# A change to a kernel

A Trainium2 kernel in raw Bass. Each change is traced through the code before it is run; then its result is given, and at the end why.

## The inputs

From the reference program:

~~~python
kernel_name = 'mk_decoder_preln_d2_seqx_r8_f08f6e'
~~~

The reference program's inputs, by name, type and shape:

~~~text
x: float32 [8, 128, 128]
ctx_768: float32 [8, 77, 96]
L0_attn_Wq: float32 [128, 1024]
L0_attn_Wkv: float32 [128, 2048]
L0_attn_Wo: float32 [1024, 128]
L0_attn_bo: float32 [128]
L0_attn_rel_emb: float32 [32, 16]
L0_xattn_Wq: float32 [128, 128]
L0_xattn_bq: float32 [128]
L0_xattn_Wk: float32 [96, 128]
L0_xattn_bk: float32 [128]
L0_xattn_Wv: float32 [96, 128]
L0_xattn_bv: float32 [128]
L0_xattn_Wo: float32 [128, 128]
L0_xattn_bo: float32 [128]
L0_ffn_gate_w: float32 [16, 128]
L0_ffn_expert_bias: float32 [16]
L0_ffn_w_gate: float32 [16, 128, 128]
L0_ffn_w_up: float32 [16, 128, 128]
L0_ffn_w_down: float32 [16, 128, 128]
L0_ffn_shared_gate_w: float32 [128, 128]
L0_ffn_shared_up_w: float32 [128, 128]
L0_ffn_shared_down_w: float32 [128, 128]
L1_attn_Wqkv: float32 [128, 384]
L1_attn_bqkv: float32 [384]
L1_attn_Wout: float32 [128, 128]
L1_attn_bout: float32 [128]
L1_attn_gamma: float32 [128]
L1_attn_beta: float32 [128]
L1_attn_W1: float32 [128, 512]
L1_attn_b1: float32 [512]
L1_attn_W2: float32 [512, 128]
L1_attn_b2: float32 [128]
L1_xattn_Wq: float32 [128, 128]
L1_xattn_bq: float32 [128]
L1_xattn_Wk: float32 [96, 128]
L1_xattn_bk: float32 [128]
L1_xattn_Wv: float32 [96, 128]
L1_xattn_bv: float32 [128]
L1_xattn_Wo: float32 [128, 128]
L1_xattn_bo: float32 [128]
L1_ffn_Wg: float32 [128, 8]
L1_ffn_W1: float32 [8, 128, 512]
L1_ffn_b1: float32 [8, 512]
L1_ffn_W2: float32 [8, 512, 128]
L1_ffn_b2: float32 [8, 128]
~~~

## The kernel

This version passes the check below. Parts that the changes do not touch are left out, as marked.

~~~python
from contextlib import ExitStack
import numpy as np
import concourse.bass as bass
from concourse import mybir
F32 = mybir.dt.float32
BF16 = mybir.dt.bfloat16
F32R = mybir.dt.float32r
ALU = mybir.AluOpType
ACT = mybir.ActivationFunctionType
AX = mybir.AxisListType.X
P = 128
B = 8
T = B * P
PAIRS = B // 2
PT2 = 2 * P
H = 16
DH0 = 64
DH = P // H
NKV = 77
CKV = 96
# ... lines 21 to 30 left out
NG = 4
# ... lines 32 to 38 left out
def shape_constants():
    head = np.arange(P) // DH
    head_of = (head[:, None] == np.arange(H)[None, :]).astype(np.float32)
    own = np.zeros((P, H), np.float32)
    for _, rows, h0, nh in BLOCKS:
        at = 0
        for h in range(h0, h0 + nh):
            n = P // STRIDES[h]
            own[at:at + n, h] = 1.0
            at += n
        assert at == rows
    rel = np.arange(P - 1, -P, -1)
    n = -rel
    ret = (n < 0).astype(np.int32) * 16
    n = np.abs(n)
    large = 8 + (np.log(np.maximum(n, 1).astype(np.float32) / np.float32(8))
                 / np.float32(np.log(16.0)) * np.float32(8)).astype(np.int32)
    bucket = ret + np.where(n < 8, n, np.minimum(large, 15))
    hot = (np.arange(32)[:, None] == bucket[None, :]).astype(np.float32)
    hot = np.concatenate([hot, np.zeros((32, 1), np.float32)], 1)
    pick = np.zeros((CKV, E0, P), np.float32)
    for e in range(E0):
        pick[[e, 32 + e, 64 + e], e, :] = 1.0
    earlier = (np.arange(P)[:, None] < np.arange(P)[None, :]).astype(np.float32)
    rank = np.broadcast_to(np.arange(E1, 0, -1, dtype=np.float32), (P, E1))
    in_group = (head[:, None] % HG == np.arange(HG)[None, :]).astype(np.float32)
    wide = np.concatenate([np.eye(P, dtype=np.float32), earlier, head_of, own, rank, in_group], 1)
    return np.ascontiguousarray(wide), hot, pick.reshape(CKV, E0 * P)
def program(nc, a, out, scratch, spread0, kstack):
    ctx = ExitStack()
    def tools(stack, tag):
        def sb(name, shape, dt=F32):
            return stack.enter_context(nc.sbuf_tensor(f"{tag}{name}", shape, dt))
        def ps(name, shape=(P, 512), dt=F32):
            return stack.enter_context(nc.psum_tensor(f"{tag}{name}", list(shape), dt))
        def sem(name):
            return stack.enter_context(nc.semaphore(f"{tag}{name}"))
        return sb, ps, sem
    sb, _, gsem = tools(ctx, "")
    x_all = sb("x_all", [P, B, P])
    xn_all = sb("xn_all", [P, B, P])
    xnT_all = sb("xnT_all", [P, T])
    consts = sb("consts", [P, 2 * P + 2 * H + E1 + HG])
    ident = consts[:, 0:P]
    earlier_f = consts[:, P:2 * P]
    head_of = consts[:, 2 * P:2 * P + H]
    own = consts[:, 2 * P + H:2 * P + 2 * H]
    rank = consts[:, 2 * P + 2 * H:2 * P + 2 * H + E1]
# ... lines 87 to 97 stand in the diff
    ones = sb("ones", [P, P], BF16)
    gate_w = sb("gate_w", [P, E0])
    ebias = sb("ebias", [P, E0])
    wg = sb("wg", [P, E1])
# ... lines 102 to 111 left out
    stats = sb("stats", [P, B, 6])
    stats_done, mv_done, rstd_done, normed, turn_done, copied = (
        gsem(s) for s in ("ln_stats", "ln_mv", "ln_rstd", "ln_normed", "ln_turned", "ln_copied"))
    norms = [0]
# ... lines 116 to 122 stand in the diff
            half = slice(HB * h, HB * h + HB)
            for b in range(HB * h, HB * h + HB):
                dve.bn_stats(stats[:, b, :], x_all[:, b, :]).then_inc(stats_done, 1)
            for b in range(HB * h, HB * h + HB):
# ... lines 127 to 129 left out
            dve.tensor_scalar(var[:, half], mv[:, half, 1], LN_EPS, None, ALU.add).then_inc(mv_done, 1)
        for b in range(B):
            dve.wait_ge(rstd_done, 2 * n + b // HB + 1)
            dve.tensor_scalar(xn_all[:, b, :], x_all[:, b, :], mv[:, b, 0:1], rstd[:, b:b + 1],
                              ALU.subtract, ALU.mult).then_inc(normed, 1)
    def norm_gpsimd(pool, n):
        for h in range(2):
            half = slice(HB * h, HB * h + HB)
            pool.wait_ge(mv_done, (B + 2) * n + (HB + 1) * (h + 1))
            pool.tensor_tensor(rstd[:, half], var[:, half], eps_pow[:, half], ALU.pow).then_inc(rstd_done, 1)
    def norm_tensor(pe, n, turned, half=None):
        for b in range(B) if half is None else range(HB * half, HB * half + HB):
            pe.wait_ge(normed, B * n + b + 1)
            pe.transpose(turned[b // 4][:, P * (b % 4):P * (b % 4) + P], xn_all[:, b, :], ident).then_inc(turn_done, 1)
    def norm_scalar(act, n, turned, half=None):
        for j in range(2) if half is None else (half,):
            act.wait_ge(turn_done, B * n + 4 * j + 4)
            act.activation(xnT_all[:, 512 * j:512 * j + 512], turned[j], ACT.Copy).then_inc(copied, 1)
    def layer_norm(tag, loads=None):
        with ExitStack() as st:
            _, ps, _ = tools(st, tag)
            turned = [ps(f"turned{j}")[:, :] for j in range(2)]
# ... lines 152 to 165 left out
            def _(pe):
                norm_tensor(pe, n, turned)
            @block.scalar
            def _(act):
                norm_scalar(act, n, turned)
    def setup_and_bias(bias0, w0):
        wq, wkv, wo = w0
        with ExitStack() as st:
# ... lines 174 to 183 left out
            ctxT = sb("ctxT", [CKV, B * NKV])
            wk = sb("wk", [CKV, 2, P])
            wv = sb("wv", [CKV, 2 * P])
# ... lines 187 to 195 left out
            def _(sp):
# ... lines 197 to 208 left out
                sp.dma_start(wq[:, :], a["L0_attn_Wq"]).then_inc(ld_w, 16)
                sp.dma_start(wkv[:, :], a["L0_attn_Wkv"]).then_inc(ld_w, 16)
                sp.dma_start(wo[:, :, :], a["L0_attn_Wo"].rearrange("(c p) n -> p c n", p=P)).then_inc(ld_rest, 16)
                n = 1
# ... lines 213 to 218 stand in the diff
                    sp.dma_start(rows[:, k, :], a[name].rearrange("(o n) -> o n", o=1).to_broadcast([P, P])).then_inc(ld_rest, 16)
                    n += 1
                sp.wait_ge(ld_x, 16)
                assert n == REST_LOADS
            @block.scalar
            def _(act):
# ... lines 225 to 229 left out
                act.dma_start(cols[:, :], a["cols"]).then_inc(ld_ctx, 16)
# ... lines 231 to 233 left out
                for l in range(2):
                    for j in range(2):
                        act.wait_ge(k_mm, 2 * l + j + 1)
                        act.activation(ctx_kT[l][:, 4 * j:4 * j + 4, :], p_k[2 * l + j][:, 0:4 * NKV], ACT.Identity,
                                       bias=cols[:, 3 * l + 1:3 * l + 2]).then_inc(k_out, 1)
# ... lines 239 to 241 left out
                norm_scalar(act, 0, [k[:, :] for k in p_k[2:4]])
            @block.tensor
            def _(pe):
# ... lines 245 to 257 left out
                norm_tensor(pe, 0, [k[:, :] for k in p_k[2:4]])
            @block.vector
            def _(dve):
# ... lines 261 to 265 left out
                for c in range(PAIRS):
                    dve.wait_ge(v_mm, 2 * c + 2)
                    for l in range(2):
                        src = p_v[c % 2][:, :, P * l:P * l + P].rearrange("p b (h d) -> p b h d", d=DH)
                        dve.tensor_tensor(vx[l][:, 2 * c:2 * c + 2, :, 0:DH], src,
                                          free(bv[l][:, :], [[0, 2], [DH, H], [1, DH]]), ALU.add).then_inc(v_out, 1)
# ... lines 272 to 277 left out
    def attention0(bias0, w0, setup_sems):
        wq, wkv, wo = w0
        SC = float(DH0) ** -0.5
        G = 2 * H // NG
        with ExitStack() as st:
# ... lines 283 to 301 left out
            sbk = [ps(f"score{j}", (P, NG, P)) for j in range(2)]
            tb = [ps(f"turn{j}", (P, NG, P)) for j in range(2)]
            ob = [ps(f"pv{j}", (P, NG, P)) for j in range(2)]
# ... lines 305 to 320 left out
            def _(pe):
                pe.wait_ge(ld_w, 32)
                def body(i, last):
# ... lines 324 to 340 left out
                    if i is None:
# ... lines 342 to 344 left out
                        pe.wait_ge(ld_rest, 16 * REST_LOADS)
# ... lines 346 to 390 left out
                    for t in range(4):
# ... lines 392 to 396 left out
                        for c in range(4):
                            at = P * (4 * half + c)
# ... lines 399 to 408 left out
            def _(act):
                def body(i, last):
                    def fill_out(k):
# ... lines 412 to 414 left out
                        if what == 0:
                            if hg >= 2:
                                act.wait_ge(S["scores_done"], G * i + 2 * hg - 2)
                            for half in range(2):
                                at = slice(64 * half, 64 * half + 64)
# ... lines 420 to 428 left out
                    if i is None:
                        act.activation(xs[:, :], xnT_all[:, 0:PT2], ACT.Copy).then_inc(S["xs_ready"], 1)
# ... lines 431 to 464 left out
            def _(dve):
# ... lines 466 to 468 left out
                with dve.Fori(0, PAIRS, 1) as i:
                    for n in range(G + 2):
                        if n < G:
# ... lines 472 to 476 left out
                            dve.scalar_tensor_tensor(out=s[k][:, :, :], in0=sbk[k][:, :, :], scalar=SC,
                                                     in1=bias0[:, NG * hg:NG * hg + NG, :], op0=ALU.mult,
                                                     op1=ALU.add).then_inc(S["biased"], 1)
# ... lines 480 to 482 left out
                            dve.tensor_tensor(s[k][:, :, :], s[k][:, :, :], free(m[:, k, :], [[1, NG], [0, P]]),
                                              ALU.subtract).then_inc(S["shifted"], 1)
                        if n >= 2:
# ... lines 486 to 488 left out
                            dve.reciprocal(r[:, g % 2, :], ob[g % 2][:, :, DH0]).then_inc(S["recip_done"], 1)
# ... lines 490 to 497 left out
                    dve.tensor_tensor(y[:, :, :], ob[0][:, 0:2, :], free(bo_a0, [[0, 2], [1, P]]),
                                      ALU.add).then_inc(S["y_free"], 1)
                    dve.wait_ge(S["y_free"], i + 2)
                    xp = x_all[:, bass.ds(2 * i, 2), :]
                    dve.tensor_tensor(xp, xp, y[:, :, :], ALU.add).then_inc(x_done, 1)
            @block.sync
            def _(sp):
# ... lines 505 to 513 left out
                def store_part(l, part, which):
                    for g in range(4):
                        sp.dma_start(kstack[l, :, 32 * part:32 * part + 32, g, :].rearrange("b r k -> r b k"),
# ... lines 517 to 531 left out
            def _(pool):
                pool.memset(one[:, :], 1.0).then_inc(S["one_set"], 1)
                pool.wait_ge(S["one_set"], 1)
                for l in range(2):
# ... lines 536 to 541 left out
                    pool.tensor_tensor(k_lo[:, :], whole, k_hi[:, :].bitcast(F32), ALU.subtract).then_inc(S["k_split"], 1)
# ... lines 543 to 545 left out
                    for which, (src, done) in enumerate(((k_hi, "blk_hi_done"), (k_lo, "blk_lo_done"))):
                        for b in range(B):
                            pool.tensor_tensor(blk[which][:, b, :].rearrange("p (h k) -> p h k", h=HG),
                                               free(src[:, NKV * b:NKV * b + NKV].bitcast(F32), [[0, HG], [1, NKV]]),
# ... lines 550 to 556 left out
                for e in range(E0 + 1):
                    hi, lo = (k[:, e, :, :].rearrange("p k m -> p (k m)") for k in (we_hi, we_lo))
                    pool.wait_ge(S[f"landed{e % 2}"], 16 * (e // 2 + 1))
                    pool.tensor_tensor(hi, raw[e % 2][:, :], free(one[:, :], [[0, 3 * P]]), ALU.mult).then_inc(we_split, 1)
                    pool.wait_ge(we_split, 2 * e + 1)
                    pool.tensor_tensor(lo, raw[e % 2][:, :], hi.bitcast(F32), ALU.subtract).then_inc(we_split, 1)
    def cross_attention(l, loads=None):
        SC = float(DH) ** -0.5
        STEPS = 2 * B
        SLOTS = B + 2
        KEYS = 4
# ... lines 568 to 574 stand in the diff
            p = [sb(f"p{j}", [P, 2, HG, NKV]) for j in range(2)]
            pT = [sb(f"pT{j}", [NKV, 2, HG * P]) for j in range(2)]
            m = [sb(f"m{j}", [P, 2, HG]) for j in range(2)]
            oS = [sb(f"oS{j}", [P, 4 * P]) for j in range(2)]
# ... lines 579 to 581 left out
            sbk = [ps(f"score{j}", (P, 2, 512)) for j in range(2)]
            tb = ps("turn", (P, 2, 512))
            ob = ps("pv", (P, 4 * P))
            bk = ps("back", (P, 4 * P))
            back = bk[:, :].rearrange("p (h c) -> p h c", c=32)
            norms[0] += 1
            norm = norms[0]
            turned = [tb[:, j, :] for j in range(2)]
            SPARE = HG * NKV
# ... lines 591 to 605 stand in the diff
            block = st.enter_context(nc.Block())
            def batch_at(n, lag):
                b, odd = divmod(n - lag, 2)
# ... lines 609 to 630 stand in the diff
                for b in range(KEYS, B):
                    sp.wait_ge(S["scores_done"], since["scores_done"] + 2 * (b - KEYS) + 2)
# ... lines 633 to 647 stand in the diff
                        if n >= STEPS:
                            pe.wait_ge(S["shifted"], since["shifted"] + STEPS)
                        else:
                            pe.wait_ge(S[bank_read], since[bank_read] + n - 1)
                        if b >= 1:
                            pe.wait_ge(S["x_out"], since["x_out"] + b)
                        pe.matmul(sbk[n % 2][:, 0, SPARE:SPARE + P], oT[b % 2][:, :], wox[l][:, :], start=True,
                                  stop=True).then_inc(S["y_done"], 1)
                    if n < STEPS:
                        b = n // 2
                        if n >= 2:
# ... lines 659 to 667 stand in the diff
                                           ks[b % KEYS][:, g, :], start=True, stop=True)
                        mm.then_inc(S["scores_done"], 1)
                    k, odd = divmod(n - 6, 2)
                    if not odd and 0 <= k < SLOTS:
                        if k < B:
                            pe.wait_ge(S["normed"], since["normed"] + k + 1)
                            mm = pe.transpose(bk[:, 0:P], o[k % 2][:, :], ident)
                        else:
                            pe.wait_ge(S["oT_out"], since["oT_out"] + B)
                            pe.wait_ge(S["xT_out"], since["xT_out"] + k - 2)
                        if k >= 2:
                            pe.wait_ge(S["xn_done"], since["xn_done"] + k - 1)
                            mm = pe.transpose(bk[:, P:2 * P], xn_all[:, k - 2, :], ident)
                        mm.then_inc(S["slot_done"], 1)
                    k = n - 2
                    if 0 <= k < STEPS:
# ... lines 684 to 687 left out
                        for u in range(2):
                            hg = 2 * (k % 2) + u
                            for j in range(HG):
                                mm = pe.matmul(ob[32 * j:32 * j + VW, P * hg:P * hg + P], vx[l][:, b, HG * hg + j, :],
# ... lines 692 to 703 left out
                    if b is not None:
# ... lines 705 to 707 left out
                        if b >= 3:
                            pe.wait_ge(S["xT_out"], since["xT_out"] + b - 2)
                        for hg in range(4):
                            mm = pe.transpose(bk[:, P * hg:P * hg + P], oS[b % 2][:, P * hg:P * hg + P], ident)
                        mm.then_inc(S["back_done"], 1)
# ... lines 713 to 722 stand in the diff
                    if not odd and 0 <= k < SLOTS:
                        act.wait_ge(S["slot_done"], since["slot_done"] + k + 1)
                        if k < B:
                            if k >= 2:
                                act.wait_ge(S["y_done"], since["y_done"] + k - 1)
                            act.activation(oT[k % 2][:, :], bk[:, 0:P], ACT.Copy).then_inc(S["oT_out"], 1)
                        if k >= 2:
                            act.activation(xnT_all[:, P * (k - 2):P * (k - 1)], bk[:, P:2 * P],
                                           ACT.Copy).then_inc(S["xT_out"], 1)
                    b = batch_at(n, 3)
                    if b is not None:
# ... lines 734 to 736 left out
                        act.activation(oS[b % 2][:, :], ob[:, :], ACT.Copy).then_inc(S["o_out"], 1)
# ... lines 738 to 746 left out
                            act.wait_ge(S["turn_done"], since["turn_done"] + n - 1)
                        act.activation(p[n % 2][:, :, :, :], s[n % 2][:, :, :, :], ACT.Exp,
                                       scale=SC).then_inc(S["exp_done"], 1)
# ... lines 750 to 763 stand in the diff
                        if n >= 2:
                            dve.wait_ge(S["exp_done"], since["exp_done"] + n - 1)
                        if l == 0:
# ... lines 767 to 771 left out
                    if b is not None:
                        dve.wait_ge(S["y_done"], since["y_done"] + b + 1)
                        dve.wait_ge(S["with_bias"], since["with_bias"] + 1)
                        dve.tensor_tensor(x_all[:, b, :], sbk[n % 2][:, 0, SPARE:SPARE + P], x_all[:, b, :],
                                          ALU.add).then_inc(S["x_out"], 1)
# ... lines 777 to 780 left out
                    if n < STEPS:
# ... lines 782 to 785 left out
                        else:
                            dve.wait_ge(S["max_done"], since["max_done"] + n + 1)
                            dve.tensor_tensor(s[n % 2][:, :, :, :], scores(n), maxima,
                                              ALU.subtract).then_inc(S["shifted"], 1)
                    if b is not None:
# ... lines 791 to 793 left out
                        dve.tensor_scalar(var[:, b:b + 1], mv[:, b, 1:2], LN_EPS, None,
                                          ALU.add).then_inc(S["var_done"], 1)
# ... lines 796 to 805 left out
            def _(pool):
                norm_gpsimd(pool, norm)
                pool.wait_ge(normed, B * (norm + 1))
                pool.tensor_tensor(x_all[:, :, :], x_all[:, :, :], free(bo, [[0, B], [1, P]]),
                                   ALU.add).then_inc(S["with_bias"], 1)
                for n in range(2 * B + 8):
                    maxima = free(m[n % 2][:, 0, 0:1], [[HG, 2], [1, HG], [0, NKV]])
                    if l == 0 and n < STEPS:
                        pool.wait_ge(S["max_done"], since["max_done"] + n + 1)
                        pool.tensor_tensor(s[n % 2][:, :, :, :], s[n % 2][:, :, :, :], maxima,
                                           ALU.subtract).then_inc(S["shifted"], 1)
                    b = batch_at(n, 8)
                    if b is not None:
# ... lines 819 to 822 left out
                        pool.tensor_scalar(xn_all[:, b, :], x_all[:, b, :], mv[:, b, 0:1], rstd[:, b:b + 1],
                                           ALU.subtract, ALU.mult).then_inc(S["xn_done"], 1)
# ... lines 825 to 845 left out
def split_weights(dve, comb, experts, parts, rest, split, before=0):
    left, n = comb, before
    for k in range(3):
        part = parts[:, :, 32 * k:32 * k + experts]
        dve.tensor_copy(part, left).then_inc(split, 1)
        n += 1
        dve.wait_ge(split, n)
        if k < 2:
            dve.tensor_tensor(rest[:, :, 0:experts], left, part, ALU.subtract).then_inc(split, 1)
# ... lines 855 to 857 left out
def mixture0(nc, tools, spread, x_all, xnT_all, consts, tables, w_hi, w_lo, w_split):
    ident = consts[:, 0:P]
    _, _, _, _, gate_w, ebias, _, _, _, routing = tables
    HALF = T // 2
    HB = B // 2
# ... lines 863 to 869 left out
    with ExitStack() as st:
        sb, ps, sem = tools(st, "e0_")
# ... lines 872 to 888 left out
        S = {n: sem(n) for n in names} | routing
# ... lines 890 to 893 left out
        def _(sp):
            for half in range(2):
                part = slice(HALF * half, HALF * half + HALF)
                sp.wait_ge(S["wT_ready"], half + 1)
                sp.dma_start(spread[:, part], wT[:, part]).then_inc(S["spread_out"], 16)
                sp.wait_ge(S["spread_out"], 16 * (half + 1))
                for u in range(N):
# ... lines 901 to 906 left out
                    sp.dma_start(c[k % NC][:, :], spread[e:e + 1, part].to_broadcast([P, HALF])).then_inc(
# ... lines 908 to 962 left out
        def _(act):
# ... lines 964 to 968 left out
            def combine_out(half):
                part = slice(HALF * half, HALF * half + HALF)
                act.wait_ge(S["wT_turned"], half + 1)
                act.activation(wT[:, part], rb[0:E0, :], ACT.Copy).then_inc(S["wT_ready"], 1)
# ... lines 973 to 977 left out
            for half in range(2):
                part = slice(HALF * half, HALF * half + HALF)
                act.activation(x_hi[:, part], xnT_all[:, part], ACT.Copy).then_inc(S["x_hi_done"], 1)
# ... lines 981 to 1006 left out
        def _(dve):
            for half in range(2):
                part = slice(HALF * half, HALF * half + HALF)
                dve.wait_ge(S["x_hi_done"], half + 1)
                dve.tensor_tensor(x_lo[:, part], xnT_all[:, part], x_hi[:, part].bitcast(F32),
                                  ALU.subtract).then_inc(S["x_lo_done"], 1)
# ... lines 1013 to 1018 left out
            def route(half):
                mine = range(HB * half, HB * half + HB)
                at = slice(HB * half, HB * half + HB)
# ... lines 1022 to 1042 left out
            def low_part(u):
# ... lines 1044 to 1046 left out
                dve.tensor_tensor(h_lo[u % 2][:, :], h[u % 2][:, :], h_hi[u % 2][:, :].bitcast(F32),
                                  ALU.subtract).then_inc(S["lo_done"], 1)
            def add_out(half):
                dve.wait_ge(S["turn_done"], half + 1)
                xp = x_all[:, HB * half:HB * half + HB, :]
                dve.tensor_tensor(xp, rb[:, :].rearrange("p (b d) -> p b d", d=P), xp, ALU.add).then_inc(S["added"], 1)
# ... lines 1053 to 1062 left out
def attention1(nc, a, tools, layer_norm, x_all, xn_all, xnT_all, consts, rows, cols, eps_pow):
# ... lines 1064 to 1069 left out
    SPLIT = 512
# ... lines 1071 to 1080 left out
    HB = B // 2
# ... lines 1082 to 1086 left out
    with ExitStack() as top:
        sb, _, top_sem = tools(top, "a1_")
# ... lines 1089 to 1094 left out
        qs = [sb(f"qs{j}", [P, P]) for j in range(2)]
# ... lines 1096 to 1121 left out
        with ExitStack() as st:
            _, ps, sem = tools(st, "b1_")
            sbk = [ps(f"score{j}") for j in range(4)]
            tb = [ps(f"turn{j}", (P, 4, P)) for j in range(2)]
            pv = [ps(f"pv{j}") for j in range(2)]
            ob = [k[:, 0:H * (DH + 1)].rearrange("p (h d) -> p h d", h=H) for k in pv]
# ... lines 1128 to 1141 left out
            def _(pe):
# ... lines 1143 to 1155 left out
                def body(i, first, steps):
                    last = isinstance(i, int) and i == PAIRS
                    for n in steps:
# ... lines 1159 to 1171 left out
                        if here(first, last, k):
# ... lines 1173 to 1178 left out
                            for j, (col, n_rows, _, _) in enumerate(GBLOCKS[g]):
                                at = col - SPLIT * g
# ... lines 1181 to 1219 left out
            def _(act):
                act.preload_act_table(ACT.Exp)
                for h in range(2):
# ... lines 1223 to 1226 left out
                    for k, j in enumerate((1, 0)):
                        act.wait_ge(S["qk_done"], 2 * h + k + 1)
                        act.activation((q, kk)[j][:, HT * h:HT * h + HT], sbk[2 * h + j][:, :], ACT.Identity,
                                       bias=cols[:, 6 + j:7 + j]).then_inc(S["qk_out"], 1)
# ... lines 1231 to 1260 left out
                for h in range(2):
                    act.wait_ge(S["oT_done"], HB * (h + 1))
                    act.activation(oT[:, HT * h:HT * h + HT], sbk[h][:, :], ACT.Identity,
                                   bias=cols[:, 8:9]).then_inc(S["oT_out"], 1)
                for h in range(2):
# ... lines 1266 to 1268 left out
                    for f in range(NF):
                        act.wait_ge(S["up_done"], NF * h + f + 1)
                        act.activation(rl[:, f, HT * h:HT * h + HT], sbk[f][:, :], ACT.Relu,
                                       bias=cols[:, 9 + f:10 + f]).then_inc(S["relu_done"], 1)
            @block.gpsimd
            def _(pool):
                pool.wait_ge(S["qk_out"], 4)
                with pool.Fori(0, B, 1) as b:
                    for h0, nh, stride, col in CLASSES:
                        keys = P // stride
# ... lines 1279 to 1287 left out
            def _(dve):
# ... lines 1289 to 1292 left out
                for h in range(2):
                    dve.wait_ge(S["v_done"], h + 1)
                    for r0, r1, h0, h1 in ((0, P, 0, 10), (0, 64, 10, 14), (64, 80, 14, 16)):
                        src = tb[h][r0:r1, :, DH * h0:DH * h1].rearrange("p b (h d) -> p b h d", d=DH)
# ... lines 1297 to 1299 left out
                def body(i, first, steps):
                    last = isinstance(i, int) and i == PAIRS
                    for n in steps:
                        if not last:
# ... lines 1304 to 1306 left out
                            for h0, nh, stride, col in GROUPS[g]:
                                keys, c0 = P // stride, col - SPLIT * g
# ... lines 1309 to 1313 left out
                            for k, (h0, nh, stride, col) in enumerate(GROUPS[g]):
                                keys, c0 = P // stride, col - SPLIT * g
# ... lines 1316 to 1321 left out
                        if g == 1 and here(first, last, b):
                            dve.wait_ge(S["pv_done"], NGP * i + 2 * b + 2)
                            dve.reciprocal(r[:, b % 2, :], ob[b % 2][:, :, DH]).then_inc(S["recip_done"], 1)
# ... lines 1325 to 1337 left out
                def norm(k, h):
# ... lines 1339 to 1341 left out
                    dve.tensor_scalar(var[:, HB * h:HB * h + HB], mv[:, HB * h:HB * h + HB, 1], LN_EPS, None,
                                      ALU.add).then_inc(S["var_ready"], 1)
# ... lines 1344 to 1353 left out
                for h in range(2):
                    norm(h, h)
                    dve.tensor_tensor(hs[h], ys[h], free(beta, [[0, HB], [1, P]]), ALU.add).then_inc(S["h_ready"], 1)
# ... lines 1357 to 1364 left out
def mixture1(nc, a, tools, cross_attention, x_all, xn_all, xnT_all, consts, tables):
    ident = consts[:, 0:P]
    rank = consts[:, 2 * P + 2 * H:2 * P + 2 * H + E1]
    pick, ident_bf, earlier, ones, _, _, wg, b2, x_done, routing = tables
    NF = FF // P
    with ExitStack() as top:
        sb, _, top_sem = tools(top, "m1_")
# ... lines 1372 to 1384 left out
        landed = [top_sem(f"landed{j}") for j in range(2)]
        b1_landed = [top_sem(f"b1_landed{j}") for j in range(2)]
        def load(sp, j, e):
            sp.dma_start(w1[j][:, :], a["L1_ffn_W1"][bass.ds(e, 1), :, :].rearrange(
                "o p m -> (o p) m")).then_inc(landed[j], 16)
            sp.dma_start(w2[j][:, :, :], a["L1_ffn_W2"][bass.ds(e, 1), :, :].rearrange(
                "o (f p) d -> (o p) f d", p=P)).then_inc(landed[j], 16)
# ... lines 1392 to 1399 left out
        HALF = T // 2
        with ExitStack() as st:
# ... lines 1402 to 1414 left out
            turned = cb[0][0:CKV, :].bitcast(BF16)
# ... lines 1416 to 1430 left out
            def _(pe):
# ... lines 1432 to 1435 left out
                def hidden(u, k, j, lot, first=False):
                    half = k % 2
                    part = slice(HALF * half, HALF * half + HALF)
                    if half == 0:
                        pe.wait_ge(S["w1_split"], 2 * (2 * lot + j + 1))
                    for f in range(NF):
                        if not first or k >= 1:
                            pe.wait_ge(S["gelu_done"], NF * (u - 1) + f + 1)
                        product(hb[f][:, :], w1_hi[j][:, P * f:P * f + P], w1_lo[j][:, P * f:P * f + P],
                                x_hi[:, part], x_lo[:, part]).then_inc(S["h_done"], 1)
# ... lines 1446 to 1508 left out
            def _(act):
                def gelus(u, k, j, lot, first=False):
# ... lines 1511 to 1517 left out
                    for f in range(NF + 1):
                        if f < NF:
                            act.wait_ge(S["h_done"], NF * u + f + 1)
                            act.activation(h[half][f], hb[f][:, :], ACT.Gelu,
                                           bias=b1[j][:, f:f + 1]).then_inc(S["gelu_done"], 1)
# ... lines 1523 to 1532 left out
                for k in range(2):
                    part = slice(HALF * k, HALF * k + HALF)
                    act.activation(x_hi[:, part], xnT_all[:, part], ACT.Copy).then_inc(S["x_hi_done"], 1)
# ... lines 1536 to 1541 left out
                act.activation(wT[:, :], turned, ACT.Copy).then_inc(S["wT_ready"], 1)
# ... lines 1543 to 1551 left out
            def _(pool):
# ... lines 1553 to 1556 left out
                def split(hi, lo, full, done, count):
                    pool.tensor_tensor(hi, full, free(one[:, :], [[0, FF]]), ALU.mult).then_inc(done, 1)
                    pool.wait_ge(done, 2 * count + 1)
                    pool.tensor_tensor(lo, full, hi.bitcast(F32), ALU.subtract).then_inc(done, 1)
                def split_expert(e, j, lot, first):
                    pool.wait_ge(landed[j], 32 * (lot + 1))
# ... lines 1563 to 1574 left out
            def _(dve):
                for k in range(2):
                    part = slice(HALF * k, HALF * k + HALF)
                    dve.wait_ge(S["x_hi_done"], k + 3)
                    dve.tensor_tensor(x_lo[:, part], xnT_all[:, part], x_hi[:, part].bitcast(F32),
                                      ALU.subtract).then_inc(S["x_lo_done"], 1)
# ... lines 1581 to 1599 left out
                dve.tensor_tensor(gates[:, :, :], logits[:, :, :], each(v1), ALU.subtract).then_inc(S["exp_ready"], 1)
# ... lines 1601 to 1626 left out
                done(dve.tensor_tensor(comb[:, :, :], comb[:, :, :], t2[:, :, :], ALU.add))
# ... lines 1628 to 1630 left out
                def unit(u, half, bias):
                    dve.wait_ge(S["y_done"], u + 1)
                    dve.wait_ge(S["c_out"], u + 1)
                    dve.scalar_tensor_tensor(out=t[half][:, :], in0=yb[half][:, :], scalar=bias, in1=cs[half][:, :],
                                             op0=ALU.add, op1=ALU.mult).then_inc(S["scaled"], 1)
                    dve.wait_ge(S["scaled"], u + 1)
                    dve.tensor_tensor(acc[:, half, :], acc[:, half, :], t[half][:, :], ALU.add).then_inc(S["added"], 1)
                def low_parts(u, half, first=False):
                    if not first:
                        dve.wait_ge(S["y_done"], u - 1)
                    for f in range(NF):
                        dve.wait_ge(S["hi_done"], NF * u + f + 1)
                        dve.tensor_tensor(h_lo[half][f][:, :], h[half][f], h_hi[half][f][:, :].bitcast(F32),
                                          ALU.subtract).then_inc(S["lo_done"], 1)
# ... lines 1645 to 1652 left out
                for half in range(2):
                    dve.wait_ge(S["turn_done"], half + 1)
                    xp = x_all[:, 4 * half:4 * half + 4, :]
                    dve.tensor_tensor(xp, hb[half][:, :].rearrange("p (b d) -> p b d", d=P), xp,
                                      ALU.add).then_inc(x_done, 1)
_PLAIN = ["x", "L0_attn_Wq", "L0_attn_Wkv", "L0_attn_Wo", "L0_attn_bo", "L0_attn_rel_emb", "L0_xattn_Wq",
# ... lines 1659 to 1662 left out
def kernel(**inputs):
    import concourse.bacc as _bacc
    from concourse.bass_utils import run_bass_kernel_spmd as _run
    g = {k: np.asarray(v) for k, v in inputs.items()}
    arrays = {n: np.ascontiguousarray(g[n]) for n in _PLAIN}
    arrays["ctxT"] = np.ascontiguousarray(g["ctx_768"].transpose(2, 0, 1).reshape(CKV, B * NKV))
    arrays["gate_wT"] = np.ascontiguousarray(g["L0_ffn_gate_w"].T)
    w = [np.concatenate([g["L0_ffn_" + n], g["L0_ffn_shared_" + s][None]]) for n, s in
         (("w_gate", "gate_w"), ("w_up", "up_w"), ("w_down", "down_w"))]
    arrays["experts0"] = np.ascontiguousarray(np.stack([x.transpose(0, 2, 1) for x in w], 2))
# ... lines 1673 to 1680 stand in the diff
         for n, v in arrays.items()}
    out = nc.dram_tensor("out_0", (B, P, P), F32, kind="ExternalOutput").ap()
    scratch = nc.dram_tensor("scratch", (H, 2 * P), F32, kind="Internal").ap()
    spread0 = nc.dram_tensor("spread0", (E0, T), F32, kind="Internal").ap()
    kstack = nc.dram_tensor("kstack", (2, B, CKV, 4, HG * NKV), F32, kind="Internal").ap()
    program(nc, a, out, scratch, spread0, kstack)
    r = _run(nc, [{"in_" + n: v for n, v in arrays.items()}], core_ids=[0])
    return r.results[0]["out_0"]
~~~

## The check

Each version is built for the chip and then run in the instruction-level simulator with its race detector on. The run must end, and the outputs must be finite and agree with the reference within bounds. A version can fail by a data race, a semaphore race, a deadlock, NaN or inf, wrong values, a read of memory that it has not written, or a refusal by the build. The simulator fills memory that was never written with NaN and refuses most reads of bytes that still belong to an earlier tile. The race detector takes semaphore waits and drains, with what follows from them, as order. Queue order serves between TensorE's matmuls and transposes, except in the row-tile case below; on another engine it does not order a compute instruction's write after an earlier compute instruction's read, whatever the distance. It also counts as data races, when nothing orders them, two engines on one PSUM bank and 32-partition quadrant, reads included; two matmuls from different row tiles of one tiling mode into one bank and quadrant; and two Pool instructions in which different Q7 cores both read or both write the same 16 partitions, the cores being counted from each operand's start partition. A wait on an engine's compute instruction covers its earlier compute instructions. Most reads of SBUF or PSUM bytes last written under another tensor's name are refused, padding included.

## Change 1, to the kernel above

~~~diff
--- before.py
+++ after.py
@@ -87,11 +87,12 @@
     head_in_group = consts[:, 2 * P + 2 * H + E1:]
     rows = sb("rows", [P, 8, P])
     bo_a0, bo_x0, bout_a1, b2_a1, gamma, beta, bo_x1 = (rows[:, k, :] for k in range(7))
-    cols = sb("cols", [P, 16])
+    cols = sb("cols", [P, 24])
     ctx_kT = [sb(f"ctx_kT{l}", [P, B, NKV]) for l in range(2)]
     vx = [sb(f"vx{l}", [NKV, B, H, VW]) for l in range(2)]
     wqx = [sb(f"wqx{l}", [P, P]) for l in range(2)]
     wox = [sb(f"wox{l}", [P, P]) for l in range(2)]
+    wq_three = [sb(f"wq_three{l}", [P, 4, CKV]) for l in range(2)]
     pick = sb("pick", [CKV, E0, P], BF16)
     ident_bf = sb("ident_bf", [P, P], BF16)
     earlier = sb("earlier", [P, P], BF16)
@@ -116,7 +117,7 @@
     xsem = {}
     ld_w = gsem("ld_w")
     ld_rest = gsem("ld_rest")
-    REST_LOADS = 12
+    REST_LOADS = 14
     HB = B // 2
     def norm_vector(dve, n):
         for h in range(2):
@@ -213,6 +214,8 @@
                 for l, tag in ((0, "L0_xattn_"), (1, "L1_xattn_")):
                     sp.dma_start(wqx[l][:, :], a[tag + "Wq"]).then_inc(ld_rest, 16)
                     sp.dma_start(wox[l][:, :], a[tag + "Wo"]).then_inc(ld_rest, 16)
+                    sp.dma_start(wq_three[l][:, :, :].rearrange("p g m -> p (g m)"), a[f"wq_three{l}"]).then_inc(ld_rest, 16)
+                    n += 1
                     n += 2
                 for k, name in enumerate(("L0_attn_bo", "L0_xattn_bo", "L1_attn_bout", "L1_attn_b2", "L1_attn_gamma",
                                           "L1_attn_beta", "L1_xattn_bo")):
@@ -568,7 +571,8 @@
         bo = (bo_x0, bo_x1)[l]
         with ExitStack() as st:
             sb, ps, sem = tools(st, f"x{l}_")
-            q_hi, q_lo = (sb(n, [P, T], F32R) for n in ("q_hi", "q_lo"))
+            LATER = T - PT2
+            q_hi, q_lo = (sb(n, [P, LATER], F32R) for n in ("q_hi", "q_lo"))
             qs = sb("qs", [CKV, 4, T], F32R)
             ks = [sb(f"ks{j}", [CKV, 4, HG * NKV], F32R) for j in range(KEYS)]
             s = [sb(f"s{j}", [P, 2, HG, NKV]) for j in range(2)]
@@ -591,15 +595,16 @@
             names = ("q_done", "q_out", "scores_done", "scores_read", "max_done", "shifted", "exp_done", "turn_done",
                      "turned_out", "pv_done", "o_out", "back_done", "recip_done", "normed", "slot_done", "oT_out",
                      "y_done", "with_bias", "x_out", "stats_done", "aggr_done", "var_done", "rstd_done", "xn_done",
-                     "xT_out", "pv_zeroed", "q_hi_out", "q_lo_out") + tuple(
-                         f"qs_landed{j}" for j in range(4)) + tuple(f"ks_landed{j}" for j in range(KEYS))
+                     "xT_out", "pv_zeroed", "q_hi_out", "q_lo_out", "first_done", "first_hi", "first_lo") + tuple(
+                         f"qs_landed{j}" for j in range(2)) + tuple(f"ks_landed{j}" for j in range(KEYS))
             if not xsem:
                 xsem.update({n: gsem("x_" + n) for n in names})
             S = xsem
             one_layer = {"q_done": 2, "q_hi_out": 2, "q_lo_out": 2, "with_bias": 1, "pv_zeroed": 1, "slot_done": SLOTS}
             one_layer |= {n: STEPS for n in ("scores_done", "scores_read", "max_done", "shifted", "exp_done",
                                              "turn_done", "turned_out", "pv_done")}
-            one_layer |= {f"qs_landed{j}": 16 * 6 for j in range(4)}
+            one_layer |= {n: 4 for n in ("first_done", "first_hi", "first_lo")}
+            one_layer |= {f"qs_landed{j}": 16 * 12 for j in range(2)}
             one_layer |= {f"ks_landed{j}": 16 * (B // KEYS) for j in range(KEYS)}
             since = {n: l * one_layer.get(n, B) for n in names}
             bank_read = "scores_read" if l == 0 else "shifted"
@@ -609,22 +614,29 @@
                 return b if not odd and 0 <= b < B else None
             def scores(n):
                 return sbk[n % 2][:, :, 0:HG * NKV].rearrange("p u (h k) -> p u h k", h=HG)
+            def later_part(j):
+                at = slice(0, PT2) if j == 0 else slice(PT2, LATER)
+                return at, slice(at.start + PT2, at.stop + PT2)
+            def first_bank(g):
+                return sbk[g // 2][0:CKV, g % 2, 0:PT2]
+            def later_bank(j):
+                return bk[:, 0:PT2] if j == 0 else ob[:, :]
             @block.sync
             def _(sp):
                 def keys(b):
                     sp.dma_start(ks[b % KEYS][:, :, :].bitcast(F32), kstack[l, b]).then_inc(S[f"ks_landed{b % KEYS}"], 16)
                 keys(0)
+                keys(1)
                 for j in range(2):
-                    half = slice(512 * j, 512 * j + 512)
-                    for pair in range(2):
-                        landed = S[f"qs_landed{2 * j + pair}"]
-                        for part, (src, out) in enumerate(((q_hi, "q_hi_out"), (q_hi, "q_hi_out"), (q_lo, "q_lo_out"))):
-                            sp.wait_ge(S[out], since[out] + j + 1)
-                            for g in (2 * pair, 2 * pair + 1):
-                                sp.dma_start(qs[32 * part:32 * part + 32, g, half].bitcast(F32),
-                                             src[32 * g:32 * g + 32, half].bitcast(F32)).then_inc(landed, 16)
+                    at, to = later_part(j)
+                    landed = S[f"qs_landed{j}"]
+                    for part, (src, out) in enumerate(((q_hi, "q_hi_out"), (q_hi, "q_hi_out"), (q_lo, "q_lo_out"))):
+                        sp.wait_ge(S[out], since[out] + j + 1)
+                        for g in range(4):
+                            sp.dma_start(qs[32 * part:32 * part + 32, g, to].bitcast(F32),
+                                         src[32 * g:32 * g + 32, at].bitcast(F32)).then_inc(landed, 16)
                     if j == 0:
-                        for b in range(1, KEYS):
+                        for b in range(2, KEYS):
                             keys(b)
                 if loads is not None:
                     loads(sp)
@@ -633,15 +645,32 @@
                     keys(b)
             @block.tensor
             def _(pe):
-                for j in range(2):
-                    norm_tensor(pe, norm, turned, half=j)
-                    pe.wait_ge(copied, 2 * norm + j + 1)
-                    pe.matmul(sbk[j][:, 0, :], wqx[l][:, :], xnT_all[:, 512 * j:512 * j + 512], start=True,
+                def first(g):
+                    pe.matmul(first_bank(g), wq_three[l][:, g, :], xnT_all[:, 0:PT2], start=True,
+                              stop=True).then_inc(S["first_done"], 1)
+                def later(j):
+                    _, to = later_part(j)
+                    pe.matmul(later_bank(j), wqx[l][:, :], xnT_all[:, to], start=True,
                               stop=True).then_inc(S["q_done"], 1)
-                pe.wait_ge(S["q_hi_out"], since["q_hi_out"] + 2)
-                pe.wait_ge(S["q_lo_out"], since["q_lo_out"] + 2)
-                pe.wait_ge(S["pv_zeroed"], since["pv_zeroed"] + 1)
+                norm_tensor(pe, norm, turned, half=0)
+                pe.wait_ge(copied, 2 * norm + 1)
+                first(0)
+                first(1)
+                norm_tensor(pe, norm, turned, half=1)
                 for n in range(2 * SLOTS + 5):
+                    if n == 1:
+                        first(2)
+                        first(3)
+                        later(0)
+                        pe.wait_ge(copied, 2 * norm + 2)
+                        later(1)
+                    if n == 2:
+                        pe.wait_ge(S["pv_zeroed"], since["pv_zeroed"] + 1)
+                    if n < 2:
+                        pe.wait_ge(S["first_lo"], since["first_lo"] + 2 * n + 2)
+                    if n in (4, 8):
+                        landed = f"qs_landed{n // 4 - 1}"
+                        pe.wait_ge(S[landed], since[landed] + 16 * 12)
                     b = batch_at(n, 7)
                     if b is not None:
                         pe.wait_ge(S["oT_out"], since["oT_out"] + b + 1)
@@ -659,9 +688,6 @@
                             pe.wait_ge(S[bank_read], since[bank_read] + n - 1)
                         if n % 2 == 0:
                             pe.wait_ge(S[f"ks_landed{b % KEYS}"], since[f"ks_landed{b % KEYS}"] + 16 * (b // KEYS + 1))
-                        if b % 4 == 0:
-                            landed = f"qs_landed{2 * (b // 4) + n % 2}"
-                            pe.wait_ge(S[landed], since[landed] + 16 * 6)
                         for u in range(2):
                             g = 2 * (n % 2) + u
                             mm = pe.matmul(sbk[n % 2][:, u, 0:HG * NKV], qs[:, g, P * b:P * b + P],
@@ -713,10 +739,20 @@
             @block.scalar
             def _(act):
                 act.preload_act_table(ACT.Exp)
+                def first_high(g):
+                    act.wait_ge(S["first_done"], since["first_done"] + g + 1)
+                    act.activation(qs[:, g, 0:PT2], first_bank(g), ACT.Identity,
+                                   bias=cols[0:CKV, 16 + 4 * l + g:17 + 4 * l + g]).then_inc(S["first_hi"], 1)
+                norm_scalar(act, norm, turned, half=0)
+                first_high(0)
+                first_high(1)
+                norm_scalar(act, norm, turned, half=1)
+                first_high(2)
+                first_high(3)
                 for j in range(2):
-                    norm_scalar(act, norm, turned, half=j)
+                    at, _ = later_part(j)
                     act.wait_ge(S["q_done"], since["q_done"] + j + 1)
-                    act.activation(q_hi[:, 512 * j:512 * j + 512], sbk[j][:, 0, :], ACT.Identity,
+                    act.activation(q_hi[:, at], later_bank(j), ACT.Identity,
                                    bias=cols[:, 3 * l:3 * l + 1]).then_inc(S["q_hi_out"], 1)
                 for n in range(2 * SLOTS + 5):
                     k, odd = divmod(n - 6, 2)
@@ -750,14 +786,29 @@
             @block.vector
             def _(dve):
                 norm_vector(dve, norm)
-                dve.memset(ob[:, :], 0.0).then_inc(S["pv_zeroed"], 1)
-                for j in range(2):
-                    half = slice(512 * j, 512 * j + 512)
+                def first_low(g):
+                    low = slice(64, CKV)
+                    dve.wait_ge(S["first_hi"], since["first_hi"] + g + 1)
+                    dve.scalar_tensor_tensor(out=qs[low, g, 0:PT2], in0=first_bank(g)[low, :],
+                                             scalar=cols[low, 16 + 4 * l + g:17 + 4 * l + g],
+                                             in1=qs[low, g, 0:PT2].bitcast(F32), op0=ALU.add,
+                                             op1=ALU.subtract).then_inc(S["first_lo"], 1)
+                def later_low(j):
+                    at, _ = later_part(j)
                     dve.wait_ge(S["q_hi_out"], since["q_hi_out"] + j + 1)
-                    dve.scalar_tensor_tensor(out=q_lo[:, half], in0=sbk[j][:, 0, :], scalar=cols[:, 3 * l:3 * l + 1],
-                                             in1=q_hi[:, half].bitcast(F32), op0=ALU.add,
+                    dve.scalar_tensor_tensor(out=q_lo[:, at], in0=later_bank(j), scalar=cols[:, 3 * l:3 * l + 1],
+                                             in1=q_hi[:, at].bitcast(F32), op0=ALU.add,
                                              op1=ALU.subtract).then_inc(S["q_lo_out"], 1)
+                first_low(0)
+                first_low(1)
                 for n in range(2 * B + 8):
+                    if n == 1:
+                        first_low(2)
+                        first_low(3)
+                        for j in range(2):
+                            later_low(j)
+                        dve.wait_ge(S["q_lo_out"], since["q_lo_out"] + 2)
+                        dve.memset(ob[:, :], 0.0).then_inc(S["pv_zeroed"], 1)
                     maxima = free(m[n % 2][:, 0, 0:1], [[HG, 2], [1, HG], [0, NKV]])
                     if n < STEPS:
                         dve.wait_ge(S["scores_done"], since["scores_done"] + n + 1)
@@ -1673,8 +1724,14 @@
     arrays["b1_1"] = np.ascontiguousarray(g["L1_ffn_b1"].reshape(E1, FF // P, P).transpose(0, 2, 1))
     names = ("L0_xattn_bq", "L0_xattn_bk", "L0_xattn_bv", "L1_xattn_bq", "L1_xattn_bk", "L1_xattn_bv")
     pad = np.zeros((3, P), np.float32)
+    three = np.zeros((8, P), np.float32)
+    for l, n in enumerate(("L0_xattn_bq", "L1_xattn_bq")):
+        three[4 * l:4 * l + 4, 0:CKV] = np.tile(g[n].reshape(4, 1, 32), (1, 3, 1)).reshape(4, CKV)
     arrays["cols"] = np.ascontiguousarray(np.concatenate(
-        [np.stack([g[n] for n in names]), g["L1_attn_bqkv"].reshape(3, P), g["L1_attn_b1"].reshape(4, P), pad]).T)
+        [np.stack([g[n] for n in names]), g["L1_attn_bqkv"].reshape(3, P), g["L1_attn_b1"].reshape(4, P), pad, three]).T)
+    for l in range(2):
+        wq = g[f"L{l}_xattn_Wq"].reshape(P, 4, 1, 32)
+        arrays[f"wq_three{l}"] = np.ascontiguousarray(np.tile(wq, (1, 1, 3, 1)).reshape(P, 4 * CKV))
     arrays["consts"], arrays["hot"], arrays["pick"] = shape_constants()
     nc = _bacc.Bacc("TRN2", target_bir_lowering=False, num_devices=1)
     a = {n: nc.dram_tensor("in_" + n, v.shape, mybir.dt.from_np(v.dtype), kind="ExternalInput").ap()
~~~

### Trace

1. The hunks, in order.
- `cols` grows to `[P, 24]`.
- New `wq_three[l]`, `[P, 4, CKV]` fp32.
- `REST_LOADS` goes from 12 to 14.
- One more DMA per layer on `ld_rest`, with `n += 1`.
- `q_hi` and `q_lo` shrink to `[P, LATER]`, LATER = 1024 − 256 = 768.
- New semaphores `first_done`, `first_hi`, `first_lo`, 4 per layer; `qs_landed` becomes two semaphores of 16·12.
- Helpers: `first_bank(g)` is `sbk[g // 2][0:96, g % 2, 0:256]`; `later_bank` is `bk[:, 0:256]` or `ob[:, :]`.
- SP: `keys(1)` moves early; the `qs` DMAs fill columns 256:512 and 512:1024.
- TensorE: `first(0)`, `first(1)` before the loop; `first(2)`, `first(3)`, `later(0)`, `later(1)` at n = 1; new waits; the waits on `q_hi_out` and `q_lo_out` are removed.
- TensorE: the old `qs_landed` wait is removed.
- ScalarE: `first_high(g)` writes `qs[:, g, 0:256]`; `q_hi` is read from `later_bank(j)`.
- VectorE: `first_low`, `later_low`; the memset of `ob` moves to n = 1.
- Host: `three` and the `wq_three` arrays.

2. Load counts. `n` starts at 1, gains 3 per layer (6) and 7 from the rows: 14, equal to `REST_LOADS`. The printed `pe.wait_ge(ld_rest, 16 * REST_LOADS)` follows the constant, so `wq_three` lands before TensorE leaves `attention0`. The host `cols` has 6 + 3 + 4 + 3 + 8 = 24 columns, and `16 + 4 * l + g` runs 16 to 23. SBUF gains 2 · 1536 + 32 bytes per partition and loses 2 · 1024 inside the cross attention; the total cannot be formed from the printed lines.

3. Per-layer semaphore totals. `first_done`, `first_hi` and `first_lo` each get 4 increments. `qs_landed{j}` gets 3 parts × 4 groups = 12 DMAs, 192, and TensorE waits for the full `16 * 12`, so no partial count meets it. `q_done`, `q_hi_out`, `q_lo_out` stay at 2. The `since` values for l = 1 agree.

4. Operand legality. `first(g)` has K = 128, M = 96, N = 256 fp32, inside one bank, from partition 0. `later(1)` writes 512 fp32 columns, exactly the bank `ob`. `first_low` takes `in0` from PSUM at partitions 64:96, and `in1`, `scalar` and `out` from SBUF at 64:96; all SBUF inputs start at partition 64, and only one tensor input is in PSUM. `qs` is written as F32R by `activation` and `scalar_tensor_tensor`, the dtype and opcodes used before for `q_hi` and `q_lo`. No printed operand breaks a rule.

5. Values. Column p of `wq_three[l][:, g, :]` is `Wq[:, 32g + p % 32]`, and `three` repeats the bias the same way. `first_high` writes the rounded q on 96 partitions; `first_low` replaces partitions 64:96 with (q + bias) − hi. That is the hi, hi, lo layout of the DMAs. `later_part(0)` gives at 0:256, to 256:512; `later_part(1)` gives at 256:768, to 512:1024. Batches 0 and 1 use columns 0:256, batches 2 and 3 start at n = 4, batches 4 to 7 at n = 8, which matches `if n in (4, 8)`.

6. Trip n = 0 on TensorE. `first(0)` and `first(1)` write both banks of `sbk[0]` after `copied >= 2 * norm + 1`, covering `xnT_all[:, 0:256]`. ScalarE reads bank g after `first_done >= g + 1`, while TensorE writes a different bank. VectorE reads it after `first_hi >= g + 1`, so the two readers are serial. The scores of n = 0 overwrite `sbk[0]` and read `qs[:, 0:2]` after `first_lo >= 2`, which closes both hazards.

7. Trip n = 1. `first(2)` and `first(3)` write `sbk[1]`; the scores follow `first_lo >= 4`. Could this cycle? VectorE reaches `first_low(2)` after its n = 0 work, which needs `scores_done >= 1`, already issued. ScalarE reaches `first_high(2)` after `norm_scalar(half=1)`, which needs `turn_done` from transposes issued before the loop. SP issues `keys(0)` and `keys(1)` before any wait, and of SP's loads n = 2 needs only `ks_landed1`. `keys(2)` follows the j = 0 DMAs, which need `q_lo_out >= 1`, produced in VectorE trip 1. VectorE trip 0 also holds left-out lines; the printed ones form no cycle.

8. Is `ob` safe? `later(1)` writes it after `copied >= 2 * norm + 2`; ScalarE reads after `q_done >= 2`; VectorE reads after `q_hi_out >= 2`. The memset follows `dve.wait_ge(S["q_lo_out"], since + 2)`, which orders the write after VectorE's own read and, through `q_hi_out`, after ScalarE's. TensorE waits `pv_zeroed` at n = 2, ahead of the first PV matmul, at k = n − 2 = 0.

9. Is `bk` safe without the removed `q_lo_out` wait? Its readers are ScalarE (`q_hi_out` 1) and `later_low(0)`. TensorE next writes `bk` at n = 6 in the slot transposes, or in the back transposes, whose lag is left out. These need PV results and so come after n = 2. `pv_zeroed` follows `q_lo_out >= 2`, which covers `later_low(0)` and the ScalarE read before it. The hazard ends at that wait.

10. Is `tb` safe? `turned[1]` is written before the loop, and ScalarE's read of it ends at `copied` 2·norm + 2, which TensorE waits for at n = 1. The probability transposes into `tb` are left out; they depend on `exp_done`, which ScalarE raises after both copies.

11. Do accumulation bits in `ob` matter? `later(1)` with `start=True` leaves the bits set on all columns, and the Trainium skill, "PSUM — Partial Sum Buffer", states that a VectorE memset changes no bit and that zero is the one seed safe either way. The start flag of the PV matmul is left out. With it or without it, the first round writes onto zeros, and rows outside `32 * j:32 * j + VW` stay zero. Later rounds see bits left by the PV matmuls themselves.

12. Freshness of reads. `first_bank(g)` is read only at 0:96 × 0:256, exactly what `first(g)` wrote under `sbk`. `bk[:, 0:256]` and all of `ob` are written under their own names first. The `y` matmul at `SPARE` = `HG * NKV` in `sbk` begins at n = 7, long after the `first_lo` waits. Engine writes to `qs[:, g, 0:256]` and DMA writes to columns 256 onward share no bytes. The DMAs read `q_hi` and `q_lo` after `q_hi_out` and `q_lo_out` at j + 1. `first_low` reads `cols` after `first_hi`, whose activation read the same column.

13. Weighing. Counts agree, no cycle shows, and each reused bank has a wait chain. The riskiest new access is the reuse of `ob` and `bk` for the later queries, closed by `dve.wait_ge(S["q_lo_out"], since["q_lo_out"] + 2)` and TensorE's `pv_zeroed` wait at n = 2. What stays open lies in the SBUF total and left-out lines. The version is expected to pass.

Verdict before the run: it passes the check (chance of passing: 77 in 100).

### Result

The version passed the check. It also gave the right result on a Trainium2 chip.

## Why change 1 passed

A near version failed with a data race:

~~~text
PsumBankConflict: PSUM bank conflict (core 0): Activation READ(x0_score0) and the earlier PE WRITE(x0_score0) both use PSUM bank 0, partitions 0-31, and nothing orders them: the earlier instruction is PE instruction #635 and engine Activation is only synchronized with PE instructions through #634.
Prior Instruction I-1382 :  PE Matmult out=[dt.float32@x0_score0_set+256:[[1024, 96], [1, 256]]] in=[dt.float32@xnT_all_set:[[1024, 128], [1, 256]], dt.float32@wq_three0_set+96:[[384, 128], [1, 96]]] start_tensor_calc=True stop_tensor_calc=True tile_size=(128, 128) tile_position=(0, 0)  update:S[x_first_done]++1
[cut]
~~~

From that version to this one:

~~~diff
--- before.py
+++ after.py
@@ -619,5 +619,5 @@
                 return at, slice(at.start + PT2, at.stop + PT2)
             def first_bank(g):
-                return sbk[g // 2][0:CKV, 0, PT2 * (g % 2):PT2 * (g % 2) + PT2]
+                return sbk[g // 2][0:CKV, g % 2, 0:PT2]
             def later_bank(j):
                 return bk[:, 0:PT2] if j == 0 else ob[:, :]
~~~

The most fragile place was the choice of PSUM bank for the early queries. `sbk[j]` has shape `(P, 2, 512)` fp32, two banks of 2 KiB. TensorE issues `first(0)` and `first(1)` back to back, while ScalarE's `first_high(0)` waits only for `first_done >= since + 1`, so its read of group 0 is unordered with the matmul of group 1. The line `return sbk[g // 2][0:CKV, g % 2, 0:PT2]` makes that harmless, because `g % 2` selects a different bank for each group of a pair.

The near version used `sbk[g // 2][0:CKV, 0, PT2 * (g % 2):PT2 * (g % 2) + PT2]`, putting both groups into one bank at columns 0:256 and 256:512. The message names the write: I-1382, output `x0_score0_set+256`, weights `wq_three0_set+96`, which is `first(1)` of layer 0. ScalarE was synchronized only through PE #634, not #635; its read is likely `first_high(0)`.

The rule stands in the message and in the Trainium skill, "PSUM — Partial Sum Buffer": two engines on one bank and quadrant collide even at disjoint columns, with an error status and wrong reads. The two agree. The near version on a chip: not run.

The trace in hindsight. Step 6 decided it: ScalarE reads bank g "while TensorE writes a different bank", which is the property the near version lacked. Step 7 covered `first(2)` and `first(3)` only against the later scores and did not repeat the bank check; `g % 2` closes it there too. Steps 7, 9, 10 and 11 rested partly on left-out lines (VectorE trip 0, the lag of the back transposes, the transposes into `tb`, the PV start flag), and step 2 left the SBUF total open. The pass settles these for the check, and the chip run gave the right result.

To carry over. When a change lets ScalarE or VectorE read one matmul result while TensorE already issues the next, map each PSUM slice to its bank and quadrant. Disjoint columns of one bank and quadrant still conflict when nothing orders the two accesses, so the results need separate banks or quadrants, or a wait that orders the read and the later matmul, whichever comes first.
